# A change to a kernel

A Trainium2 kernel in raw Bass for eight cores. Each change is traced through the code before it is run; then its result is given, and at the end why.

## The inputs

From the reference program:

~~~python
kernel_name = 'mk_sandwich_d1_jaxref_1024_ff8ea4'
~~~

The reference program's inputs, by name, type and shape, before any split over the cores:

~~~text
L0_attn_x: float32 [2, 8192, 1024]
L0_attn_A_log: float32 [1024, 16]
L0_attn_W_B: float32 [16, 1024]
L0_attn_W_C: float32 [1024, 16]
L0_attn_D_skip: float32 [1024]
L0_attn_log_dt: float32 [1024]
L0_attn_W_in: float32 [2048, 1024]
L0_attn_b_in: float32 [2048]
L0_attn_W_out: float32 [1024, 1024]
L0_attn_b_out: float32 [1024]
L0_attn_ln_g: float32 [1024]
L0_attn_ln_b: float32 [1024]
L0_ffn_w1: float32 [4096, 1024]
L0_ffn_conv_w: float32 [4096, 1, 3]
L0_ffn_conv_b: float32 [4096]
L0_ffn_w2: float32 [1024, 4096]
~~~

## The kernel

This version passes the check below. Parts that the changes do not touch are left out, as marked.

~~~python
import numpy as np
import concourse.bass as bass
import concourse.mybir as mybir
from concourse.bass_utils import run_bass_kernel_spmd
F32 = mybir.dt.float32
BF16 = mybir.dt.bfloat16
F16 = mybir.dt.float16
F8 = mybir.dt.float8e4
I8 = mybir.dt.int8
AF = mybir.ActivationFunctionType
ALU = mybir.AluOpType
AXX = mybir.AxisListType.X
NB, L, D, S = 2, 8192, 1024, 16
DH = 4096
# ... lines 15 to 17 left out
KD = D // 128
KH = DH // 128
INV1024 = 1.0 / 1024.0
EPS = 1e-5
MAGIC = 1.5 * 2.0 ** 23
HALF16 = 1536.0
NT = 17
WT = 512
WX = WT + 2
NCK = 16
# ... lines 28 to 43 left out
AT_G = {42 + s: s for s in range(S)}
AT_AM = 58
# ... lines 46 to 53 stand in the diff
        self.sem = nc.alloc_semaphore(name)
        self.n = 0
        self.known = known.get(name, {})
        self.found = {}
    def up(self, *key, by=1):
        self.n += by
        self.found[key] = self.n
        self.found["end"] = self.n
        return self.sem, by
    def dma(self, *key):
        return self.up(*key, by=16)
    def at(self, *key):
        return self.sem, self.known.get(key, 1)
    def last(self):
        return self.sem, self.n
    def end(self):
        return self.sem, self.known.get("end", 1)
# ... lines 71 to 74 left out
def write_program(known):
    nc = bass.Bass("TRN2", target_bir_lowering=False)
    signals = {}
    def sig(name):
        if name not in signals:
            signals[name] = Signal(nc, name, known)
        return signals[name]
    def DT(n, sh, dt=F32, kind="ExternalInput"):
        return nc.dram_tensor(n, sh, dt, kind=kind).ap()
# ... lines 84 to 94 left out
    d_w1 = DT("w1_t", [128, KD * DH])
    d_cw = DT("conv_wb", [128, 4 * KH])
    d_w2 = DT("w2_t", [128, KH * D])
# ... lines 98 to 107 left out
    s_logat = nc.dram_tensor("s_logat", [S, D], F32).ap()
    s_xp2 = nc.dram_tensor("s_xp2", [D, TLOC], F32).ap()
# ... lines 110 to 116 stand in the diff
    sb_id = A("c_id", [128, 128], F32)
    sb_id16 = A("c_id16", [128, 128], F16)
    sb_cw = A("c_cw", [128, 4 * KH], F32)
# ... lines 120 to 122 left out
    sb_cst = A("c_cst", [128, 1], F32)
# ... lines 124 to 129 left out
    def at(name, shape, dt_, size):
        addr = place[0]
        place[0] = (addr + size + 31) // 32 * 32
        return nc.alloc_sbuf_tensor_at(name, shape, dt_, offset=addr)
# ... lines 134 to 156 left out
    sb_lat = at("f_lat", [128, 128], F32, 512)
    sb_pss = at("f_pss", [128, S], F32, 64)
# ... lines 159 to 164 stand in the diff
    sb_wr = at("f_wr", [128, 2 * D], F32, 2 * D * 4)
    sb_wh = at("f_wh", [128, 3 * D], BF16, 3 * D * 2)
# ... lines 167 to 169 left out
    sb_h = nc.alloc_sbuf_tensor_at("f_h", [128, S * 512], F32, offset=zone2)
    sb_sq = at("f_sq", [128, KD * 512], F32, KD * 512 * 4)
    sb_pk = nc.alloc_sbuf_tensor_at("f_pk", [128, 2 * 2048], F32, offset=nc.lookup_mloc(sb_sq).addr)
# ... lines 173 to 191 left out
    sb_wos = nc.alloc_sbuf_tensor_at("b_wos", [128, 4 * D], F32, offset=zone3)
# ... lines 193 to 197 left out
    sb_y4 = at("b_y4", [128, 2 * D], F32, 2 * D * 4)
    sb_cc = at("b_cc", [128, D], F32, D * 4)
# ... lines 200 to 206 stand in the diff
    sb_kbc = at("b_kbc", [128, WT], F32, WT * 4)
    place[0] = front
    sb_w1q = at("b_w1q", [128, KD * DH], F8, KD * DH)
    sb_w2q = at("b_w2q", [128, KH * D], F8, KH * D)
    sb_hq = at("b_hq", [128, KH * WT], F16, KH * WT * 2)
    sb_rbc = at("b_rbc", [128, WX], F32, WX * 4)
    place[0] = zone2
    sb_hs = at("b_hs", [128, KH * WT], F32, KH * WT * 4)
# ... lines 215 to 217 left out
    sb_h8 = at("b_h8", [128, 2 * KH * 128], I8, 2 * KH * 128)
    psum = nc.alloc_psum_tensor("psum", [128, 4096], F32).ap()
    ps = [psum[:, i * 512:(i + 1) * 512] for i in range(8)]
    psq = ps[6].bitcast(F16)
    ident, cwb, colw, xm, wct = sb_id.ap(), sb_cw.ap(), sb_colw.ap(), sb_xm.ap(), sb_wct.ap()
    la, a128, dt, c12, mg, raw = sb_la.ap(), sb_a128.ap(), sb_dt.ap(), sb_c12.ap(), sb_mg.ap(), sb_raw.ap()
    xh, xl = sb_xh.ap(), sb_xl.ap()
    ones_bc = bass.AP(sb_one.ap().tensor, 0, [[1, 128], [0, 128]])
# ... lines 226 to 228 left out
    def wscale(i):
        return colw[:, 50 + i:51 + i]
    def capd(dram_ap, off, dims):
        return bass.AP(dram_ap.tensor, off, dims)
# ... lines 233 to 259 left out
    SU_T, SU_V, SU_A, LATST = sig("setup_tensor"), sig("setup_vector"), sig("setup_scalar"), sig("logat_stored")
# ... lines 261 to 265 left out
    XTLD, XN_V, XN_A = [sig("xt_loaded0"), sig("xt_loaded1")], sig("norm_vector"), sig("norm_scalar")
    WRLD, WS_V, WS_A = [sig("wraw_loaded0"), sig("wraw_loaded1")], sig("wsplit_vector"), sig("wsplit_scalar")
    WI_T, WI_A, XZ = sig("win_tensor"), sig("win_scalar"), [sig(f"xz_stored{k}") for k in range(3)]
    LAB, P_A, G_T, G_V = [sig("logat_bc0"), sig("logat_bc1")], sig("p_scalar"), sig("g_tensor"), sig("g_vector")
    AM_T, AM_V, AMST, TOLD = sig("am_tensor"), sig("am_vector"), sig("am_stored"), sig("toep_loaded")
    Q_A, Q_T, XM_T, XM_V = sig("q_scalar"), sig("q_tensor"), sig("xmean_tensor"), sig("xmean_vector")
    XMST, XMLD, SH_T, SH_V = sig("xmean_stored"), sig("xmean_loaded"), sig("shift_tensor"), sig("shift_vector")
    WOLD, BOLD = [sig(f"wout_loaded{k}") for k in range(KD)], sig("bout_loaded")
    WO_V, WO_A = sig("wout_vector"), sig("wout_scalar")
    GXLD, GZLD, XNLD = sig("gate_x_loaded"), sig("gate_z_loaded"), [sig(f"xown_loaded{k}") for k in range(3)]
    GT_T, GT_V, GT_A = sig("gate_tensor"), sig("gate_vector"), sig("gate_scalar")
    LN_T, LN_V, LN_A, LN_G = sig("ln_tensor"), sig("ln_vector"), sig("ln_scalar"), sig("ln_gpsimd")
# ... lines 278 to 284 stand in the diff
    F_T, F_V, F_A = sig("ffn1_tensor"), sig("ffn1_vector"), sig("ffn1_scalar")
    K_T, K_V, K_A = sig("hquant_tensor"), sig("hquant_vector"), sig("hquant_scalar")
    H_T, H_V, H_A, H_G = sig("ffn2_tensor"), sig("ffn2_vector"), sig("ffn2_scalar"), sig("ffn2_gpsimd")
    OUT = [sig("out_stored0"), sig("out_stored1")]
# ... lines 289 to 303 left out
    def sync(e):
        for t, d in ((sb_vec, d_vec), (sb_wbt, d_wbt), (sb_sel, d_sel), (sb_la, d_alog), (sb_id, d_id), (sb_rev, d_rev),
                     (sb_sh1, d_sh1), (sb_i01, d_i01), (sb_pcol, d_pcol), (sb_zc, d_zc), (sb_cw, d_cw),
                     (sb_hcol, d_hcol)):
            e.dma_start(out=t.ap(), in_=d).then_inc(*CONST.dma())
        e.dma_start(out=s_am[:, 0:128], in_=d_zpad).then_inc(*AMST.dma())
        for ic in range(KD):
            e.dma_start(out=sb_nat.ap()[:, ic * D:(ic + 1) * D], in_=d_wnat[:, ic * D:(ic + 1) * D]
                        ).then_inc(*NATLD[ic].dma())
# ... lines 313 to 316 left out
        e.wait_ge(*SU_V.at("lat"))
        for dc in range(KD):
            e.dma_start(out=capd(s_logat, dc * 128, [[D, S], [1, 128]]), in_=sb_lat.ap()[dc * 16:(dc + 1) * 16, :]
                        ).then_inc(*LATST.dma())
# ... lines 321 to 323 left out
        for i, (mi, n) in enumerate(GROUPS):
# ... lines 325 to 329 left out
            e.dma_start(out=capd(s_xp2 if m < 8 else s_sz, (m % 8) * 128 * TLOC + n * TC, [[TLOC, 128], [1, TC]]),
                        in_=sb_o.ap()[:, (i % 3) * TC:(i % 3) * TC + TC]).then_inc(*XZ[i % 3].dma(i))
            if i + 1 in AT_P:
# ... lines 333 to 338 left out
                e.dma_start(out=sb_lab.ap()[:, (s % 2) * D:(s % 2) * D + D],
                            in_=capd(s_logat, s * D, [[1, 1], [0, 128], [1, D]])).then_inc(*LAB[s % 2].dma(s))
            if i == AT_AM:
                e.wait_ge(*AM_V.end())
                e.dma_start(out=s_am[:, 128:256], in_=sb_amt.ap()).then_inc(*AMST.dma())
                e.wait_ge(*AMST.end())
                e.dma_start(out=caps(sb_toep, 0, [[S * NQ, 128], [NQ, S], [1, NQ]]),
                            in_=capd(s_am, 0, [[1, 128], [256, S], [1, NQ]])).then_inc(*TOLD.dma())
# ... lines 347 to 351 left out
            if i == AT_TOEP + 1:
                e.wait_ge(*XM_V.end())
                e.dma_start(out=sb_bo.ap(), in_=d_bout).then_inc(*BOLD.dma())
                for g in range(4):
                    x = sb_xmt.ap()[32 * g:32 * g + 17, :]
                    src = bass.AP(x.tensor, x.offset + 1, [[4 * NQ, 16], [NQ, 4], [1, 128]])
                    e.dma_start(out=capd(s_xm, g * TLOC + 1, [[128, 16], [4 * TLOC, 4], [1, 128]]), in_=src
                                ).then_inc(*XMST.dma())
                    src = bass.AP(x.tensor, x.offset, [[4 * NQ, 1], [NQ, 4], [1, 1]])
                    e.dma_start(out=capd(s_xm, g * TLOC, [[1, 1], [4 * TLOC, 4], [1, 1]]), in_=src,
                                allow_slow_non_contiguous=True).then_inc(*XMST.dma())
                    src = bass.AP(x.tensor, x.offset + 16 * 4 * NQ + 1, [[4 * NQ, 1], [NQ, 4], [1, 1]])
                    e.dma_start(out=capd(s_xm, g * TLOC + TOWN + 1, [[1, 1], [4 * TLOC, 4], [1, 1]]), in_=src,
                                allow_slow_non_contiguous=True).then_inc(*XMST.dma())
                e.wait_ge(*XMST.end())
                e.dma_start(out=xm, in_=s_xm).then_inc(*XMLD.dma())
                e.dma_start(out=wct, in_=d_wct).then_inc(*WCTLD.dma())
# ... lines 369 to 374 stand in the diff
        for t in range(NT):
            w = t // 4
# ... lines 377 to 387 left out
            e.dma_start(out=capd(s_x2, t * 128 * D, [[D, h], [1, D]]),
                        in_=sb_y4.ap()[0:h, (t % 2) * D:(t % 2) * D + D]).then_inc(*X2ST[t % 2].dma(t))
            if t == 11:
                e.wait_ge(*XQST.at(1))
# ... lines 392 to 412 stand in the diff
                e.wait_ge(*H_V.at("out", t - 2))
                e.dma_start(out=capd(d_out, (t - 2) * 128 * D, [[D, 128], [1, D]]),
                            in_=sb_x2t.ap()[:, (t % 2) * D:(t % 2) * D + D]).then_inc(*OUT[t % 2].dma(t - 2))
                e.wait_ge(*OUT[t % 2].last())
            e.dma_start(out=sb_x2t.ap()[:, (t % 2) * D:(t % 2) * D + D],
                        in_=capd(s_x2, (1 + t * 128) * D, [[D, 128], [1, D]])).then_inc(*X2LD[t % 2].dma(t))
            if t in (0, 2, 6):
                w = (t + 2) // 4
                e.wait_ge(*F_T.at("mm", w, KH - 1))
                s_xqld(e, w + 1)
        for t in range(14, 16):
            e.wait_ge(*H_V.at("out", t))
            e.dma_start(out=capd(d_out, t * 128 * D, [[D, 128], [1, D]]),
                        in_=sb_x2t.ap()[:, (t % 2) * D:(t % 2) * D + D]).then_inc(*OUT[t % 2].dma(t))
# ... lines 427 to 430 left out
    def s_wout(e, k):
        if k == 0:
            e.wait_ge(*G_T.end())
        if k > 3:
            e.wait_ge(*WO_V.at("lo", k - 4))
        e.dma_start(out=wos_of(k), in_=d_wout[:, k * D:(k + 1) * D]).then_inc(*WOLD[k].dma())
    def s_xt(e, n):
        if n > 1:
            e.wait_ge(*XN_V.at("lo", n - 2, KD - 1))
        e.dma_start(out=caps(sb_xt, (n % 2) * KD * TC, [[2 * KD * TC, 128], [TC, KD], [1, TC]]),
                    in_=capd(d_xt, n * TC, [[KD * TLOC, 128], [TLOC, KD], [1, TC]])).then_inc(*XTLD[n % 2].dma(n))
    def s_win(e, mi):
        if mi > 1:
            e.wait_ge(*WS_V.at(mi - 2))
        e.dma_start(out=sb_wr.ap()[:, (mi % 2) * D:(mi % 2) * D + D], in_=d_win[MORDER[mi]]
                    ).then_inc(*WRLD[mi % 2].dma(mi))
    def s_gate(e, w):
        n, c = win_cols(w), w * WT
        e.dma_start(out=caps(sb_gx, 0, [[KD * WT, 128], [WT, KD], [1, n]]),
                    in_=capd(s_xp2, c, [[TLOC, 128], [128 * TLOC, KD], [1, n]])).then_inc(*GXLD.dma(w))
        e.dma_start(out=caps(sb_gz, 0, [[KD * WT, 128], [WT, KD], [1, n]]),
                    in_=capd(s_sz, c, [[TLOC, 128], [128 * TLOC, KD], [1, n]])).then_inc(*GZLD.dma(w))
    def s_xown(e, t):
        h = tile_rows(t)
        e.dma_start(out=sb_xn.ap()[0:h, (t % 3) * D:(t % 3) * D + D],
                    in_=capd(d_xo, t * 128 * D, [[D, h], [1, D]])).then_inc(*XNLD[t % 3].dma(t))
    def s_xqst(e, w):
        n, c = win_cols(w), w * WT
        e.wait_ge(*LN_A.at("xq", min(w * 4 + 3, 16)))
        e.dma_start(out=capd(s_xq, c, [[TLOC, 128], [128 * TLOC, KD], [1, n]]),
                    in_=caps(sb_xqs, 0, [[KD * WT, 128], [WT, KD], [1, n]])).then_inc(*XQST.dma(w))
# ... lines 462 to 464 left out
    def tensor(e):
# ... lines 466 to 477 left out
        for jc in range(KD):
            e.wait_ge(*SU_V.at("mt", jc // 4))
            e.matmul(ps[5][:, jc * RV:jc * RV + RV], sb_mt.ap()[:, jc * 128:jc * 128 + 128], sb_sel.ap(),
                     start=True, stop=True).then_inc(*SU_T.up("m"))
        e.wait_ge(*SU_V.at("mg"))
# ... lines 483 to 503 left out
        for i, (mi, n) in enumerate(GROUPS):
# ... lines 505 to 522 left out
            if i in AT_G:
                t_g(e, AT_G[i])
# ... lines 525 to 538 stand in the diff
                    g = s % 4
                    e.matmul(qbank(s)[32 * g:32 * g + 17, 0:NQ], caps(sb_u, s * NC + CPAST, [[S * NC, 128], [1, 17]]),
# ... lines 541 to 548 left out
        e.wait_ge(*WO_V.end())
        e.wait_ge(*WO_A.end())
        for t in range(NT):
# ... lines 552 to 556 left out
            for half in range(2):
                out = ps[(t % 2) * 2 + half][0:h, :]
                e.matmul(out, sb_on.ap()[:, 0:h], sb_bo2.ap()[:, half * 512:half * 512 + 512], start=True, stop=False
                         ).then_inc(*GT_T.up())
                for pi in range(3):
                    y, wo = (sb_yl if pi == 2 else sb_yh).ap(), (sb_wol if pi == 1 else sb_woh).ap()
                    for k in range(KD):
                        e.matmul(out, y[:, o + k * WT:o + k * WT + h], wo[:, k * D + half * 512:k * D + half * 512 + 512],
# ... lines 565 to 567 left out
                    t_xmc(e, w + 1, mo)
            if t > 1:
# ... lines 570 to 575 stand in the diff
            if w:
                t_ffn2(e, 4 * w - 2, 0)
            t_kred(e, w)
            if w:
                for kh in range(16):
                    t_ffn2_step(e, 4 * w - 2, 1, kh)
# ... lines 582 to 584 left out
            if w:
                for kh in range(16, KH):
                    t_ffn2_step(e, 4 * w - 2, 1, kh)
                for half in range(2):
                    t_ffn2(e, 4 * w - 1, half)
# ... lines 590 to 595 stand in the diff
        return sb_first.ap()
    def t_run(e, v):
# ... lines 598 to 672 left out
    def t_ffn1(e, w):
# ... lines 674 to 679 left out
        for mh in range(KH):
            b = ((w * 33 + mh + 1) % 2) * 2
            if w == 0 and mh % 4 == 0:
                e.wait_ge(*W1LD[mh // 4].end())
# ... lines 684 to 712 left out
    def t_ffn2(e, t, half):
        for kh in range(KH):
            t_ffn2_step(e, t, half, kh)
    def t_ffn2_step(e, t, half, kh):
        w, i = t // 4, t % 4
        if half == 0 and kh == 0:
# ... lines 719 to 731 stand in the diff
        e.wait_ge(*SU_V.last())
        e.memset(sb_first.ap()[0:1, 0:1], 1.0).then_inc(*SU_V.up())
        e.memset(sb_sq1.ap()[:, 17:18], 1.0).then_inc(*SU_V.up())
        e.memset(caps(sb_mg, 16, [[KD * 32, 128], [32, KD]]), 1.0).then_inc(*SU_V.up())
        e.wait_ge(*CONST.end())
        e.wait_ge(*SU_A.at("dt"))
        e.tensor_scalar(dt[:, 0:8], dt[:, 0:8], 1e-4, 1.0, op0=ALU.max, op1=ALU.min).then_inc(*SU_V.up("dt"))
        e.wait_ge(*SU_V.last())
        e.tensor_scalar(dt[:, 8:16], dt[:, 0:8], -1.0, None, op0=ALU.mult).then_inc(*SU_V.up())
        e.wait_ge(*SU_V.last())
        e.wait_ge(*SU_A.at("ea"))
        for dc in range(KD):
            sl = la[:, dc * 16:(dc + 1) * 16]
            e.tensor_scalar(sl, sl, dt[:, 8 + dc:9 + dc], None, op0=ALU.mult).then_inc(*SU_V.up("la"))
        e.wait_ge(*SU_A.at("abar"))
        e.tensor_scalar(la, la, 1e-8, 1.0 - 1e-8, op0=ALU.max, op1=ALU.min).then_inc(*SU_V.up("clip"))
        e.wait_ge(*SU_T.at("dtsum"))
        e.tensor_reduce(dt[:, 16:17], ps[7][:, 0:8], axis=AXX, op=ALU.add).then_inc(*SU_V.up())
        e.wait_ge(*SU_V.last())
        e.tensor_scalar(dt[:, 16:17], dt[:, 16:17], INV1024 * INV1024, None, op0=ALU.mult).then_inc(*SU_V.up())
        e.wait_ge(*SU_T.at("la"))
        e.tensor_copy(sb_lat.ap(), ps[6][:, 0:128]).then_inc(*SU_V.up("lat"))
        e.wait_ge(*SU_T.at("mt"))
        for jh in range(2):
            e.tensor_copy(sb_mt.ap()[:, jh * 512:jh * 512 + 512], ps[3 + jh]).then_inc(*SU_V.up("mt", jh))
        e.wait_ge(*SU_T.at("m"))
        for jc in range(KD):
            e.tensor_scalar(mg[:, jc * 32:jc * 32 + 16], ps[5][:, jc * RV:jc * RV + 16], dt[:, 16:17], vc("gc", jc),
                            op0=ALU.mult, op1=ALU.mult).then_inc(*SU_V.up("mg"))
        e.tensor_copy(caps(sb_m, 0, [[KD * 16, 128], [16, KD], [1, 16]]),
                      bass.AP(psum.tensor, 5 * 512, [[4096, 128], [RV, KD], [1, 16]])).then_inc(*SU_V.up("m"))
# ... lines 763 to 778 left out
        for i in range(len(GROUPS)):
# ... lines 780 to 792 left out
                v_scan(e, AT_G[i])
            if i == AT_AM:
# ... lines 795 to 810 stand in the diff
                    for g in range(4):
                        e.tensor_copy(sb_xmt.ap()[32 * g:32 * g + 17, q * NQ:q * NQ + NQ],
# ... lines 813 to 820 left out
        for t in range(NT):
# ... lines 822 to 824 left out
            e.wait_ge(*LN_A.at("x1", t))
            if t > 1:
                e.wait_ge(*LN_A.at("c", t - 2))
                e.wait_ge(*X2ST[t % 2].at(t - 2))
            e.tensor_tensor(y, pair((t % 2) * 2, h), sb_x1.ap()[0:h, b:b + D], op=ALU.add).then_inc(*LN_V.up("y4", t))
            v_stats(e, y, h, sc(MV4, 2 * t, 2)[0:h, :] if False else mv(0, t)[0:h, :], t, LN_V)
            e.tensor_scalar(sc(RS4, t)[0:h, :], mv(0, t)[0:h, 1:2], EPS, None, op0=ALU.add).then_inc(*LN_V.up())
            e.tensor_scalar(sc(NB4, t)[0:h, :], mv(0, t)[0:h, 0:1], -1.0, None, op0=ALU.mult).then_inc(*LN_V.up())
            e.wait_ge(*LN_V.last())
            e.reciprocal(sc(RS4, t)[0:h, :], sc(RS4, t)[0:h, :]).then_inc(*LN_V.up("mv4", t))
            if w < 4:
                v_gate(e, w + 1, 2 * i)
            e.wait_ge(*LN_A.at("t", t))
            e.wait_ge(*XNLD[t % 3].at(t))
            e.tensor_tensor(y, y, sb_xn.ap()[0:h, (t % 3) * D:(t % 3) * D + D], op=ALU.add).then_inc(*LN_V.up("x2", t))
            v_stats(e, y, h, mv(1, t)[0:h, :], t, LN_V)
            e.tensor_scalar(sc(KK, t)[0:h, :], mv(1, t)[0:h, 1:2], EPS, None, op0=ALU.add).then_inc(*LN_V.up())
            e.tensor_scalar(sc(NMU, t)[0:h, :], mv(1, t)[0:h, 0:1], -1.0, None, op0=ALU.mult).then_inc(*LN_V.up())
            e.wait_ge(*LN_V.last())
# ... lines 844 to 852 stand in the diff
            e.wait_ge(*LN_V.last())
            e.wait_ge(*LN_A.at("rs2", t))
# ... lines 855 to 857 left out
            e.reciprocal(sc(KR, t)[0:h, :], sc(MX, t)[0:h, :]).then_inc(*LN_V.up())
            e.wait_ge(*LN_V.last())
            e.tensor_scalar(sc(KK, t)[0:h, :], sc(KK, t)[0:h, :], sc(KR, t)[0:h, :], 127.0, op0=ALU.mult, op1=ALU.mult
# ... lines 861 to 891 stand in the diff
        e.wait_ge(*WO_V.last())
        e.tensor_tensor(sb_bo2.ap()[:, 0:D], sb_bo.ap(), sb_bo2.ap()[:, D:2 * D], op=ALU.subtract).then_inc(*WO_V.up())
        e.wait_ge(*WO_V.last())
        e.tensor_copy(sb_bo2.ap()[0:1, 0:D], sb_bo2.ap()[0:1, D:2 * D]).then_inc(*WO_V.up())
# ... lines 896 to 906 left out
    def v_cols(e, c0, c1, key):
# ... lines 908 to 917 left out
        e.tensor_scalar(c(V1), c(VAR), EPS, None, op0=ALU.add).then_inc(*CO_V.up())
        e.wait_ge(*CO_V.last())
        e.reciprocal(c(V1), c(V1)).then_inc(*CO_V.up("i1", key))
# ... lines 921 to 923 left out
        e.tensor_scalar(c(V2), c(VAR2), EPS, None, op0=ALU.add).then_inc(*CO_V.up())
        e.wait_ge(*CO_V.last())
        e.reciprocal(c(V2), c(V2)).then_inc(*CO_V.up("i2", key))
# ... lines 927 to 931 left out
    def v_u(e):
# ... lines 933 to 943 left out
        e.tensor_tensor(u, u, r, op=ALU.add).then_inc(*CO_V.up())
# ... lines 945 to 947 left out
        e.tensor_tensor(u, u, r, op=ALU.add).then_inc(*CO_V.up("u"))
# ... lines 949 to 958 left out
    def v_norm(e, n):
        e.wait_ge(*XTLD[n % 2].at(n))
        e.wait_ge(*AB_A.at(n))
        for k in range(KD + 1):
# ... lines 963 to 968 left out
            if k:
                o = (k - 1) * TLOC + n * TC
                e.wait_ge(*XN_A.at(n, k - 1))
                e.scalar_tensor_tensor(xl[:, o:o + TC], xt_of(n, k - 1), vc("bc", k - 1), xh[:, o:o + TC],
                                       op0=ALU.add, op1=ALU.subtract).then_inc(*XN_V.up("lo", n, k - 1))
    def v_scan(e, s):
# ... lines 975 to 978 left out
                      caps(sb_a128, s, [[128, 128], [16, KD], [0, 63]])).then_inc(*G_V.up())
        e.wait_ge(*G_V.last())
# ... lines 981 to 990 stand in the diff
        for j in range(2):
# ... lines 992 to 1017 left out
    def ev_of(w, mh):
        o = ((w * KH + mh) % 3) * WX
# ... lines 1020 to 1022 left out
    def v_ffn1(e, w):
        for g in range(KH + 3):
# ... lines 1025 to 1027 left out
                v_ffn2_out(e, 4 * (w - 2) + 3)
            if w and g == 22:
# ... lines 1030 to 1035 stand in the diff
                if g == 0:
                    e.wait_ge(*F_A.at("rbc", w))
                e.tensor_tensor(ev_of(w, g), psum[:, b * 512 + 255:b * 512 + 255 + WX], sb_rbc.ap(), op=ALU.mult
                                ).then_inc(*F_V.up("ev", w, g))
            if 1 <= g <= KH:
                m, x = g - 1, ev_of(w, g - 1)
                e.wait_ge(*F_A.at("tap0", w, m))
                e.scalar_tensor_tensor(hs_of(m), x[:, 1:1 + WT], cwb[:, m * 3 + 1:m * 3 + 2], hs_of(m),
                                       op0=ALU.mult, op1=ALU.add).then_inc(*F_V.up())
                e.wait_ge(*F_V.last())
                e.scalar_tensor_tensor(hs_of(m), x[:, 2:2 + WT], cwb[:, m * 3 + 2:m * 3 + 3], hs_of(m),
                                       op0=ALU.mult, op1=ALU.add).then_inc(*F_V.up("conv", w, m))
# ... lines 1048 to 1054 left out
    def v_acc(e, w, m):
        e.wait_ge(*F_A.at("abs", w, m))
# ... lines 1057 to 1059 left out
    def v_hquant(e, w):
# ... lines 1061 to 1064 left out
        e.tensor_reduce(am, ps[kbank(w)].rearrange("p (a b) -> p a b", a=4), axis=AXX, op=ALU.max).then_inc(*K_V.up())
# ... lines 1066 to 1068 left out
        e.reciprocal(k, m).then_inc(*K_V.up())
        e.tensor_scalar(i2, m, wscale(2), 1.0 / 127.0, op0=ALU.mult, op1=ALU.mult).then_inc(*K_V.up())
# ... lines 1071 to 1076 left out
        for i in range(4):
# ... lines 1078 to 1081 left out
            for half in range(2):
                e.tensor_tensor(h8_of(i, half), hs_slice(i, half),
                                bass.AP(sb_kbc.ap().tensor, i * 128, [[WT, 128], [0, 16], [1, 128]]), op=ALU.mult
                                ).then_inc(*K_V.up("hk", w, i, half))
# ... lines 1086 to 1098 left out
        for half in range(2):
# ... lines 1100 to 1109 left out
    def v_ffn2_out(e, t):
# ... lines 1111 to 1114 left out
        e.scalar_tensor_tensor(x, pair(b), rs, x, op0=ALU.mult, op1=ALU.add).then_inc(*H_V.up("stt", t))
        H_V.found[("out", t)] = H_V.n
    def scalar(e):
# ... lines 1118 to 1121 left out
        e.wait_ge(*SU_V.at("la"))
        e.activation(la, la, AF.Exp).then_inc(*SU_A.up("abar"))
        e.wait_ge(*SU_V.at("clip"))
        e.activation(la, la, AF.Ln).then_inc(*SU_A.up("ln"))
        e.wait_ge(*SU_A.last())
        e.activation(a128, la, AF.Exp, scale=128.0).then_inc(*SU_A.up("a128"))
# ... lines 1128 to 1136 left out
        for i, (mi, n) in enumerate(GROUPS):
# ... lines 1138 to 1155 left out
            if i in AT_P:
                s = AT_P[i]
                e.wait_ge(*LAB[s % 2].at(s))
                if s > 1:
                    e.wait_ge(*G_T.at(s - 2))
# ... lines 1161 to 1167 stand in the diff
                e.activation(sb_woh.ap()[:, k * D:(k + 1) * D], wos_of(k), AF.Copy).then_inc(*WO_A.up("hi", k))
            if i in AT_Q:
                q, h = AT_Q[i]
                for d4 in range(4):
                    for g in range(4):
# ... lines 1173 to 1176 left out
                        e.activation(sb_q2.ap()[:, (n8 % 8) * NQ:(n8 % 8) * NQ + NQ], sb_i01.ap(), AF.Exp,
                                     scale=la[:, k:k + 1]).then_inc(*Q_A.up(n8))
# ... lines 1179 to 1184 left out
        for t in range(NT):
# ... lines 1186 to 1190 left out
            e.activation(sc(RS4, t)[0:h, :], sc(RS4, t)[0:h, :], AF.Sqrt).then_inc(*LN_A.up())
            e.wait_ge(*LN_A.last())
            e.activation(sc(NB4, t)[0:h, :], sc(NB4, t)[0:h, :], AF.Copy, scale=sc(RS4, t)[0:h, :]).then_inc(*LN_A.up())
            e.wait_ge(*LN_A.last())
            e.activation(y, y, AF.Identity, scale=sc(RS4, t)[0:h, :], bias=sc(NB4, t)[0:h, :]).then_inc(*LN_A.up("t", t))
            if w < 4:
                a_gatehi(e, w + 1, 2 * i)
            e.wait_ge(*LN_V.at("nmu", t))
# ... lines 1199 to 1206 stand in the diff
            if t > 2:
                e.wait_ge(*LN_T.at("xq", t - 3))
            e.activation(sb_q.ap()[0:h, (t % 3) * D:(t % 3) * D + D], cc, AF.Copy, scale=sc(KK, t)[0:h, :], bias=HALF16
                         ).then_inc(*LN_A.up("q", t))
# ... lines 1211 to 1215 left out
            a_hquant(e, w)
        for half in range(2):
# ... lines 1218 to 1228 stand in the diff
        e.wait_ge(*XRLD[v % 2].at(v))
        for h in range(2):
# ... lines 1231 to 1253 left out
    def a_xhi(e, n):
        for k in range(KD):
# ... lines 1256 to 1267 stand in the diff
        if t > 1:
            e.wait_ge(*LN_V.at("y4", t - 2))
        e.activation(sb_x1.ap()[0:h, b:b + D], sb_xn.ap()[0:h, (t % 3) * D:(t % 3) * D + D], AF.Identity,
                     scale=sb_xc.ap()[0:h, t:t + 1], bias=sb_xc.ap()[0:h, NT + t:NT + t + 1]).then_inc(*LN_A.up("x1", t))
# ... lines 1272 to 1279 left out
    def a_xq(e, t):
        h, o = tile_rows(t), (t % 4) * 128
        e.wait_ge(*LN_T.at("xq", t))
        if t % 4 == 0 and t:
            e.wait_ge(*XQST.at(t // 4 - 1))
        e.activation(caps(sb_xqs, o, [[KD * WT, 128], [WT, KD], [1, h]]),
                     bass.AP(psq.tensor, psq.offset, [[8192, 128], [128, KD], [1, h]]), AF.Copy, bias=-HALF16
                     ).then_inc(*LN_A.up("xq", t))
# ... lines 1288 to 1296 stand in the diff
            if w and g == 22:
# ... lines 1298 to 1303 stand in the diff
                e.wait_ge(*F_V.at("ev", w, g))
                if w and g == 0:
                    e.wait_ge(*K_V.at("hk", w - 1, 3, 1))
                e.activation(hs_of(g), ev_of(w, g)[:, 0:WT], AF.Copy, scale=cwb[:, g * 3:g * 3 + 1]
                             ).then_inc(*F_A.up("tap0", w, g))
            if g:
                e.wait_ge(*F_V.at("conv", w, g - 1))
                e.activation(hs_of(g - 1), hs_of(g - 1), AF.Silu, bias=cwb[:, 96 + g - 1:97 + g - 1]
                             ).then_inc(*F_A.up("silu", w, g - 1))
            if g and g % 2 == 0:
# ... lines 1314 to 1319 left out
                e.activation((sb_acc if g == 2 else sb_abs).ap(), hs_of(g - 2, 2), AF.Abs
                             ).then_inc(*F_A.up("abs", w, g - 2))
    def a_hquant(e, w):
# ... lines 1323 to 1330 left out
        if w == 0:
            e.wait_ge(*XQST.end())
# ... lines 1333 to 1337 left out
    def a_hcast(e, w, i, half):
        if w:
            e.wait_ge(*H_T.at("mm", 4 * (w - 1) + i, 1))
        e.wait_ge(*K_V.at("hk", w, i, half))
        o = i * KH * 128 + half * 16 * 128
        e.activation(sb_hq.ap()[:, o:o + 2048], sb_h8.ap()[:, (i % 2) * KH * 128 + half * 2048:
                                                         (i % 2) * KH * 128 + half * 2048 + 2048], AF.Copy
                     ).then_inc(*K_A.up("hq", w, i, half))
    def a_ffn2(e, t):
# ... lines 1347 to 1352 left out
        e.activation(rs, rs, AF.Copy, scale=fcol(w, 3, i, 1)).then_inc(*H_A.up())
        e.wait_ge(*H_A.last())
        e.activation(nb, nb, AF.Copy, scale=rs).then_inc(*H_A.up())
        e.wait_ge(*H_A.last())
        e.wait_ge(*X2LD[t % 2].at(t))
        e.activation(x, x, AF.Identity, bias=hcolumn(t, 1)).then_inc(*H_A.up("x", t))
    def gpsimd(e):
        for v in range(len(RUNS)):
            c0, c1 = RUNS[v]
            n = (c1 - c0) * 128
            if v > 1:
# ... lines 1364 to 1390 stand in the diff
        block.vector(vector)
        block.scalar(scalar)
        block.gpsimd(gpsimd)
    return nc, {name: s.found for name, s in signals.items()}
# ... lines 1395 to 1434 left out
    for core in range(8):
# ... lines 1436 to 1461 left out
    for core in range(8):
# ... lines 1463 to 1465 left out
~~~

## The check

Each version is built for the chip and then run in the instruction-level simulator with its race detector on. The run must end, and the outputs must be finite and agree with the reference within bounds. A version can fail by a data race, a semaphore race, a deadlock, NaN or inf, wrong values, a read of memory that it has not written, or a refusal by the build. The simulator fills memory that was never written with NaN and refuses most reads of bytes that still belong to an earlier tile.

## Change 1, to the kernel above

~~~diff
--- before.py
+++ after.py
@@ -46,8 +46,9 @@
 AT_Q = {59 + j: (j // 2, j % 2) for j in range(8)}
 AT_QM = {60 + j: (j // 2, j % 2) for j in range(8)}
 AT_TOEP = 69
-AT_ABS = {36 + c: c for c in range(2 * NCK)}
-AT_WSUM = 70
+AT_ABS = {36 + c: c for c in range(NCK)}
+AT_WSUM = 52
+AT_TERN = {54 + c: c for c in range(NCK)}
 AT_WOUT = {70 + k: k for k in range(KD)}
 class Signal:
     def __init__(self, nc, name, known):
@@ -110,7 +111,7 @@
     s_sz = nc.dram_tensor("s_sz", [D, TLOC], F32).ap()
     s_x2 = nc.dram_tensor("s_x2", [TLOC, D], F32).ap()
     s_xq = nc.dram_tensor("s_xq", [D, TLOC], F16).ap()
-    s_wq = nc.dram_tensor("s_wq", [128, 2 * NCK * 2048], F8).ap()
+    s_wq = nc.dram_tensor("s_wq", [128, NCK * 2048], F8).ap()
     s_am = nc.dram_tensor("s_am", [S, 256], F32).ap()
     s_xm = nc.dram_tensor("s_xm", [S, TLOC], F32).ap()
     A = nc.alloc_sbuf_tensor
@@ -159,6 +160,7 @@
     sb_amt = at("f_amt", [16, 128], F32, 512)
     sb_raw = at("f_raw", [128, NC * RV], F32, NC * RV * 4)
     sb_col = at("f_col", [128, 12 * NC], F32, 12 * NC * 4)
+    sb_wq8 = nc.alloc_sbuf_tensor_at("f_wq8", [128, 2 * 2048], F8, offset=nc.lookup_mloc(sb_raw).addr)
     sb_xh = at("f_xh", [128, KD * TLOC], BF16, KD * TLOC * 2)
     sb_xl = at("f_xl", [128, KD * TLOC], BF16, KD * TLOC * 2)
     sb_nat = nc.alloc_sbuf_tensor_at("f_nat", [128, KD * D], F32, offset=nc.lookup_mloc(sb_xl).addr)
@@ -200,7 +202,6 @@
     sb_q = at("b_q", [128, 3 * D], F16, 3 * D * 2)
     sb_xqs = at("b_xqs", [128, KD * WT], F16, KD * WT * 2)
     sb_wck = at("b_wck", [128, 2 * 2048], F32, 2 * 2048 * 4)
-    sb_wq8 = at("b_wq8", [128, 2 * 2048], F8, 2 * 2048)
     place[0] = base
     sb_ev = at("b_ev", [128, 3 * WX], F32, 3 * WX * 4)
     sb_acc = at("b_acc", [128, 2 * WT], F32, 2 * WT * 4)
@@ -278,7 +279,7 @@
     X2ST, XQST = [sig("x2_stored0"), sig("x2_stored1")], sig("xq_stored")
     PKLD = [sig("wabs_loaded0"), sig("wabs_loaded1")]
     WQST = [sig("wq_stored0"), sig("wq_stored1")]
-    W1LD, W2LD = [sig(f"w1q_loaded{k}") for k in range(8)], [sig(f"w2q_loaded{k}") for k in range(4)]
+    W1LD = [sig(f"w1q_loaded{k}") for k in range(8)]
     WCKLD = [sig("wquant_loaded0"), sig("wquant_loaded1")]
     QW_T, QW_V, QW_A = sig("wquant_tensor"), sig("wquant_vector"), sig("wquant_scalar")
     XQLD, X2LD = [sig("xq_loaded0"), sig("xq_loaded1")], [sig("x2res_loaded0"), sig("x2res_loaded1")]
@@ -369,6 +370,8 @@
         for k in range(3):
             e.wait_ge(*XZ[k].end())
         e.wait_ge(*XMLD.end())
+        for k in range(2):
+            e.wait_ge(*WQST[k].end())
         s_gate(e, 0)
         for t in range(2):
             s_xown(e, t)
@@ -392,21 +395,14 @@
                 s_xqld(e, 0)
             if t == 15:
                 e.wait_ge(*GT_V.at("lo", 4, KD - 1))
-                for k in range(2):
-                    e.wait_ge(*WQST[k].at(14 + k))
                 for j in range(8):
                     e.dma_start(out=caps(sb_w1q, j * 512, [[KD * DH, 128], [DH, KD], [1, 512]]),
-                                in_=capd(s_wq, j * 512, [[2 * NCK * 2048, 128], [DH, KD], [1, 512]])).then_inc(*W1LD[j].dma())
+                                in_=capd(s_wq, j * 512, [[NCK * 2048, 128], [DH, KD], [1, 512]])).then_inc(*W1LD[j].dma())
         s_xqst(e, 3)
         s_xqst(e, 4)
-        e.wait_ge(*LN_A.at("q", 16))
+        e.wait_ge(*XQST.end())
         for k in range(2):
             e.wait_ge(*X2ST[k].end())
-            e.wait_ge(*WQST[k].end())
-        for j in range(4):
-            e.dma_start(out=sb_w2q.ap()[:, j * 8192:(j + 1) * 8192], in_=s_wq[:, 32768 + j * 8192:32768 + (j + 1) * 8192]
-                        ).then_inc(*W2LD[j].dma())
-        e.wait_ge(*XQST.end())
         e.wait_ge(*GT_T.end())
         for t in range(16):
             if t > 1:
@@ -525,14 +521,12 @@
             if i == AT_AM:
                 e.wait_ge(*P_A.end())
                 e.wait_ge(*CH_V.end())
+                e.wait_ge(*QW_V.at("scale", 1))
                 e.transpose(ps[5][0:16, 0:128], sb_pss.ap(), ident).then_inc(*AM_T.up())
             if i in AT_QM:
                 t_q(e, *AT_QM[i])
             if i == AT_WSUM:
-                e.wait_ge(*QW_V.at("sum", 2))
-                for wi in (1, 2):
-                    e.matmul(ps[5][:, 498 + wi:499 + wi], ones_bc, colw[:, wi:wi + 1], start=True, stop=True
-                             ).then_inc(*QW_T.up("sum"))
+                t_wsum(e, 1)
             if i == AT_TOEP:
                 e.wait_ge(*TOLD.end())
                 for s in range(S):
@@ -570,6 +564,7 @@
                 t_xqt(e, t - 2)
         for t in (15, 16):
             t_xqt(e, t)
+        t_wsum(e, 2)
         e.wait_ge(*LN_A.at("xq", 16))
         for w in range(4):
             t_ffn1(e, w)
@@ -590,6 +585,9 @@
         for t in range(12, 16):
             for half in range(2):
                 t_ffn2(e, t, half)
+    def t_wsum(e, wi):
+        e.wait_ge(*QW_V.at("sum", wi))
+        e.matmul(ps[5][:, 498 + wi:499 + wi], ones_bc, colw[:, wi:wi + 1], start=True, stop=True).then_inc(*QW_T.up("sum", wi))
     def qbank(s):
         return ps[(3, 4, 6, 7)[s // 4]]
     def col_first():
@@ -719,13 +717,14 @@
             e.wait_ge(*K_A.at("hq", w, i, 1))
             if t > 1:
                 e.wait_ge(*H_V.at("stt", t - 2))
-        if t == 0 and half == 0 and kh % 8 == 0:
-            e.wait_ge(*W2LD[kh // 8].end())
+        if t == 0 and half == 0 and kh % 2 == 0:
+            e.wait_ge(*QW_A.at("tern2", kh // 2))
         e.matmul(ps[4 + (t % 2) * 2 + half], sb_hq.ap()[:, i * KH * 128 + kh * 128:i * KH * 128 + kh * 128 + 128],
                  sb_w2q.ap()[:, kh * D + half * 512:kh * D + half * 512 + 512],
                  start=kh == 0, stop=kh == KH - 1).then_inc(*H_T.up("mm", t, half))
     def vector(e):
         e.memset(sb_one.ap(), 1.0).then_inc(*SU_V.up())
+        e.memset(sb_cst.ap()[:, 0:1], -MAGIC).then_inc(*SU_V.up())
         e.memset(mg, 0.0).then_inc(*SU_V.up())
         e.memset(sb_sq1.ap(), 0.0).then_inc(*SU_V.up())
         e.memset(sb_first.ap(), 0.0).then_inc(*SU_V.up())
@@ -795,16 +794,16 @@
                 e.wait_ge(*AM_T.end())
                 e.tensor_copy(sb_amt.ap(), ps[5][0:16, 0:128]).then_inc(*AM_V.up())
             if i == AT_WSUM:
-                v_wscales(e)
+                v_wsum(e, 1)
+                v_wscales(e, 1)
+            if i in AT_TERN:
+                c = AT_TERN[i]
+                e.wait_ge(*PKLD[c % 2].at(NCK + c))
+                e.tensor_scalar(pk_of(c), pk_of(c), wscale(1), MAGIC, op0=ALU.mult, op1=ALU.add).then_inc(*QW_V.up("tern", c))
             if i in AT_WOUT:
                 v_wout(e, AT_WOUT[i])
             if i == AT_TOEP + 9:
                 v_bout(e)
-            if i == AT_TOEP - 1:
-                for wi in (1, 2):
-                    e.wait_ge(*QW_A.at("abs", wi))
-                    e.tensor_reduce(colw[:, wi:wi + 1], colw[:, 16 * wi:16 * wi + 16], axis=AXX, op=ALU.add
-                                    ).then_inc(*QW_V.up("sum", wi))
             if i == AT_TOEP:
                 e.wait_ge(*XM_T.end())
                 for q in range(4):
@@ -844,9 +843,6 @@
             e.reciprocal(sc(KK, t)[0:h, :], sc(KK, t)[0:h, :]).then_inc(*LN_V.up("nmu", t))
             if w < 4:
                 v_gatelo(e, w + 1, 2 * i)
-            if t < 16:
-                v_wtern(e, 2 * t)
-                v_wtern(e, 2 * t + 1)
             e.wait_ge(*LN_A.at("c", t))
             e.tensor_reduce(sc(AM, t)[0:h, :], sb_cc.ap()[0:h, :], axis=AXX, op=ALU.max, apply_absolute_value=True
                             ).then_inc(*LN_V.up())
@@ -861,31 +857,36 @@
                             ).then_inc(*LN_V.up("k", t))
             e.tensor_scalar(sc(RC, t)[0:h, :], sc(MX, t)[0:h, :], sb_hcol.ap()[0:h, t:t + 1], 1.0 / 127.0,
                             op0=ALU.mult, op1=ALU.mult).then_inc(*LN_V.up("rc", t))
+        v_wsum(e, 2)
         e.wait_ge(*LN_V.last())
         e.wait_ge(*QW_V.last())
         e.tensor_scalar(sc(RC, 0, 16), sc(RC, 0, 16), wscale(0), None, op0=ALU.mult).then_inc(*F_V.up())
         e.tensor_scalar(sc(RC, 16)[0:2, :], sc(RC, 16)[0:2, :], wscale(0)[0:2, :], None, op0=ALU.mult
                         ).then_inc(*F_V.up("rc"))
+        v_wscales(e, 2)
         for w in range(4):
             v_ffn1(e, w)
             v_hquant(e, w)
         for t in range(11, 16):
             v_ffn2(e, t)
-    def v_wscales(e):
-        e.wait_ge(*QW_T.at("sum"))
-        for wi in (1, 2):
-            si, sw = wscale(2 * wi - 2), wscale(2 * wi - 1)
-            e.tensor_scalar(si, ps[5][:, 498 + wi:499 + wi], 1.0 / (DH * D), 1e-5, op0=ALU.mult, op1=ALU.max
-                            ).then_inc(*QW_V.up())
-            e.wait_ge(*QW_V.last())
-            e.reciprocal(sw, si).then_inc(*QW_V.up("scale"))
+    def v_wsum(e, wi):
+        e.wait_ge(*QW_A.at("abs", wi))
+        e.tensor_reduce(colw[:, wi:wi + 1], colw[:, 16 * wi:16 * wi + 16], axis=AXX, op=ALU.add
+                        ).then_inc(*QW_V.up("sum", wi))
+    def v_wscales(e, wi):
+        e.wait_ge(*QW_T.at("sum", wi))
+        si, sw = wscale(2 * wi - 2), wscale(2 * wi - 1)
+        e.tensor_scalar(si, ps[5][:, 498 + wi:499 + wi], 1.0 / (DH * D), 1e-5, op0=ALU.mult, op1=ALU.max
+                        ).then_inc(*QW_V.up())
+        e.wait_ge(*QW_V.last())
+        e.reciprocal(sw, si).then_inc(*QW_V.up("scale", wi))
+        e.wait_ge(*QW_V.last())
     def v_wout(e, k):
         e.wait_ge(*WO_A.at("hi", k))
         e.tensor_tensor(sb_wol.ap()[:, k * D:(k + 1) * D], wos_of(k), sb_woh.ap()[:, k * D:(k + 1) * D], op=ALU.subtract
                         ).then_inc(*WO_V.up("lo", k))
     def v_bout(e):
         e.memset(sb_on.ap(), 1.0).then_inc(*WO_V.up())
-        e.memset(sb_cst.ap()[:, 0:1], -MAGIC).then_inc(*WO_V.up())
         e.tensor_copy(sb_id16.ap(), ident).then_inc(*WO_V.up())
         e.wait_ge(*BOLD.end())
         e.tensor_copy(sb_bo2.ap()[:, D:2 * D], sb_bo.ap()).then_inc(*WO_V.up())
@@ -981,10 +982,10 @@
         e.wait_ge(*G_T.at(s))
         e.tensor_tensor_scan(sb_h.ap()[:, s * 512:s * 512 + 512], cf, ps[6 + s % 2], 0.0, op0=ALU.mult, op1=ALU.add
                              ).then_inc(*G_V.up(s))
-    def v_wtern(e, c):
-        ck = sb_wck.ap()[:, (c % 2) * 2048:(c % 2) * 2048 + 2048]
-        e.wait_ge(*WCKLD[c % 2].at(c))
-        e.tensor_scalar(ck, ck, wscale(1 if c < NCK else 3), MAGIC, op0=ALU.mult, op1=ALU.add).then_inc(*QW_V.up("tern", c))
+    def pk_of(c):
+        return sb_pk.ap()[:, (c % 2) * 2048:(c % 2) * 2048 + 2048]
+    def wck_of(c):
+        return sb_wck.ap()[:, (c % 2) * 2048:(c % 2) * 2048 + 2048]
     def mv(which, t):
         return sb_mv.ap()[:, which * 40 + 2 * t:which * 40 + 2 * t + 2]
     def v_stats(e, y, h, dest, t, sg):
@@ -1030,6 +1031,11 @@
                 v_ffn2_stats(e, 4 * (w - 1))
             if w and g == 24:
                 v_ffn2_out(e, 4 * (w - 1))
+            if w == 0 and g % 2 == 0 and g < KH:
+                c = g // 2
+                e.wait_ge(*WCKLD[c % 2].at(NCK + c))
+                e.tensor_scalar(wck_of(c), wck_of(c), wscale(3), MAGIC, op0=ALU.mult, op1=ALU.add
+                                ).then_inc(*QW_V.up("tern2", c))
             if g < KH:
                 b = ((w * 33 + g + 1) % 2) * 2
                 e.wait_ge(*F_T.at("mm", w, g))
@@ -1161,7 +1167,16 @@
                 e.activation(sb_p.ap()[:, (s % 2) * D:(s % 2) * D + D], sb_lab.ap()[:, (s % 2) * D:(s % 2) * D + D], AF.Exp,
                              scale=sb_pcol.ap(), accum_out=sb_pss.ap()[:, s:s + 1]).then_inc(*P_A.up(s))
             if i in AT_ABS:
-                a_wabs(e, AT_ABS[i])
+                c = AT_ABS[i]
+                e.wait_ge(*PKLD[c % 2].at(c))
+                a_wabs(e, 1, c, pk_of(c))
+            if i in AT_TERN:
+                c = AT_TERN[i]
+                e.wait_ge(*QW_V.at("tern", c))
+                if c > 1:
+                    e.wait_ge(*WQST[c % 2].at(c - 2))
+                e.activation(sb_wq8.ap()[:, (c % 2) * 2048:(c % 2) * 2048 + 2048], pk_of(c), AF.Sign,
+                             bias=sb_cst.ap()[:, 0:1], saturate=False).then_inc(*QW_A.up("tern", c))
             if i in AT_WOUT:
                 k = AT_WOUT[i]
                 e.wait_ge(*WOLD[k].end())
@@ -1199,8 +1214,8 @@
             e.activation(sc(KK, t)[0:h, :], sc(KK, t)[0:h, :], AF.Sqrt).then_inc(*LN_A.up("rs2", t))
             e.activation(cc, y, AF.Identity, bias=sc(NMU, t)[0:h, :]).then_inc(*LN_A.up("c", t))
             if t < 16:
-                for c in (2 * t, 2 * t + 1):
-                    a_wtern(e, c)
+                e.wait_ge(*WCKLD[t % 2].at(t))
+                a_wabs(e, 2, t, wck_of(t))
             if t > 1:
                 a_xq(e, t - 2)
             e.wait_ge(*LN_V.at("k", t))
@@ -1218,11 +1233,9 @@
             a_hcast(e, 3, 3, half)
         for t in range(11, 16):
             a_ffn2(e, t)
-    def a_wabs(e, c):
-        ck = sb_pk.ap()[:, (c % 2) * 2048:(c % 2) * 2048 + 2048]
-        e.wait_ge(*PKLD[c % 2].at(c))
-        e.activation(ck, ck, AF.Abs, accum_out=colw[:, 16 + c:17 + c]).then_inc(*QW_A.up("absc", c))
-        QW_A.found[("abs", 1 + c // NCK)] = QW_A.n
+    def a_wabs(e, wi, c, ck):
+        e.activation(ck, ck, AF.Abs, accum_out=colw[:, 16 * wi + c:16 * wi + c + 1]).then_inc(*QW_A.up("absc", wi, c))
+        QW_A.found[("abs", wi)] = QW_A.n
     def a_sq(e, v):
         c0, c1 = RUNS[v]
         n = (c1 - c0) * 128
@@ -1256,12 +1269,6 @@
             e.wait_ge(*XN_V.at("x", n, k))
             e.activation(xh[:, k * TLOC + n * TC:k * TLOC + n * TC + TC], xt_of(n, k), AF.Identity, bias=vc("bc", k)
                          ).then_inc(*XN_A.up(n, k))
-    def a_wtern(e, c):
-        e.wait_ge(*QW_V.at("tern", c))
-        if c > 1:
-            e.wait_ge(*WQST[c % 2].at(c - 2))
-        e.activation(sb_wq8.ap()[:, (c % 2) * 2048:(c % 2) * 2048 + 2048], sb_wck.ap()[:, (c % 2) * 2048:(c % 2) * 2048 + 2048],
-                     AF.Sign, bias=sb_cst.ap()[:, 0:1], saturate=False).then_inc(*QW_A.up("tern", c))
     def a_x1(e, t):
         h, b = tile_rows(t), (t % 2) * D
         e.wait_ge(*XNLD[t % 3].at(t))
@@ -1288,9 +1295,6 @@
     def a_rbc(e, w):
         b = (w * 33 % 2) * 2
         e.wait_ge(*F_T.at("rbc", w))
-        if w == 0:
-            e.wait_ge(*WQST[0].end())
-            e.wait_ge(*WQST[1].end())
         e.activation(sb_rbc.ap(), psum[:, b * 512 + 255:b * 512 + 255 + WX], AF.Copy).then_inc(*F_A.up("rbc", w))
     def a_ffn1(e, w):
         for g in range(KH + 1):
@@ -1298,6 +1302,14 @@
                 a_ffn2(e, 4 * (w - 1))
             if w > 1 and g == 1:
                 a_ffn2(e, 4 * (w - 2) + 3)
+            if w == 0 and g % 2 == 0 and g < KH:
+                c = g // 2
+                e.wait_ge(*QW_V.at("tern2", c))
+                if c == 0:
+                    for k in range(2):
+                        e.wait_ge(*X2ST[k].end())
+                e.activation(sb_w2q.ap()[:, c * 2048:c * 2048 + 2048], wck_of(c), AF.Sign, bias=sb_cst.ap()[:, 0:1],
+                             saturate=False).then_inc(*QW_A.up("tern2", c))
             if w and g in (3, 5):
                 a_hcast(e, w - 1, 3, g // 4)
             if g < KH:
@@ -1364,27 +1376,29 @@
                 e.wait_ge(*RN_T.at("sq", v - 2, 1))
             e.dma_start(out=caps(sb_xr, (v % 2) * KD * 512, [[2 * KD * 512, 128], [512, KD], [1, n]]),
                         in_=capd(d_xr, c0 * 128, [[KD * NC * 128, 128], [NC * 128, KD], [1, n]])).then_inc(*XRLD[v % 2].dma(v))
-        for c in range(2 * NCK):
-            if c > 1:
-                e.wait_ge(*QW_A.at("absc", c - 2))
-            else:
+        for c in range(2 * NCK + 1):
+            if c < 2:
                 e.wait_ge(*RN_T.end())
-            e.dma_start(out=sb_pk.ap()[:, (c % 2) * 2048:(c % 2) * 2048 + 2048], in_=wchunk(c)).then_inc(*PKLD[c % 2].dma(c))
+            elif c < NCK + 2:
+                e.wait_ge(*QW_A.at("absc", 1, c - 2))
+            elif c < 2 * NCK:
+                e.wait_ge(*QW_A.at("tern", c - NCK - 2))
+            if c < 2 * NCK:
+                e.dma_start(out=pk_of(c), in_=d_w1[:, (c % NCK) * 2048:(c % NCK) * 2048 + 2048]).then_inc(*PKLD[c % 2].dma(c))
+            if c > NCK:
+                s = c - NCK - 1
+                e.wait_ge(*QW_A.at("tern", s))
+                e.dma_start(out=s_wq[:, s * 2048:s * 2048 + 2048], in_=sb_wq8.ap()[:, (s % 2) * 2048:(s % 2) * 2048 + 2048]
+                            ).then_inc(*WQST[s % 2].dma(s))
         for k in range(3):
             e.wait_ge(*XZ[k].end())
         e.wait_ge(*XMLD.end())
-        for c in range(2 * NCK + 1):
-            if c < 2 * NCK:
-                if c > 1:
-                    e.wait_ge(*QW_A.at("tern", c - 2))
-                e.dma_start(out=sb_wck.ap()[:, (c % 2) * 2048:(c % 2) * 2048 + 2048], in_=wchunk(c)
-                            ).then_inc(*WCKLD[c % 2].dma(c))
-            if c:
-                e.wait_ge(*QW_A.at("tern", c - 1))
-                e.dma_start(out=s_wq[:, (c - 1) * 2048:c * 2048], in_=sb_wq8.ap()[:, ((c - 1) % 2) * 2048:((c - 1) % 2) * 2048 + 2048]
-                            ).then_inc(*WQST[(c - 1) % 2].dma(c - 1))
-    def wchunk(c):
-        return (d_w1 if c < NCK else d_w2)[:, (c % NCK) * 2048:(c % NCK) * 2048 + 2048]
+        for c in range(2 * NCK):
+            if 1 < c < NCK + 2:
+                e.wait_ge(*QW_A.at("absc", 2, c - 2))
+            elif c > 1:
+                e.wait_ge(*QW_A.at("tern2", c - NCK - 2))
+            e.dma_start(out=wck_of(c), in_=d_w2[:, (c % NCK) * 2048:(c % NCK) * 2048 + 2048]).then_inc(*WCKLD[c % 2].dma(c))
     with nc.Block() as block:
         block.sync(sync)
         block.tensor(tensor)
~~~

### Trace

1. Hunks in order.
- Schedule: `AT_ABS` covers groups 36..51, `AT_WSUM` is 52, `AT_TERN` covers 54..69.
- `s_wq` halves to 32768 columns. `sb_wq8` moves onto the bytes of `sb_raw`. `W2LD` goes.
- Sync: waits for both `WQST` ends before `s_gate(e, 0)`. The `WQST` wait at t 15 and the w2q loads go.
- Tensor: `t_wsum` at 52 and after the last `t_xqt`, in bank 5 columns 499 and 500. The AM transpose gains a wait. `t_ffn2_step` waits on `tern2`.
- Vector: `sb_cst` memset moves to setup. w1 ternary runs in the group loop, w2 sum after the LN loop, w2 ternary in `v_ffn1` w 0.
- Scalar: w1 Abs and Sign in groups, w2 Abs per LN tile, w2 Sign into `sb_w2q` in `a_ffn1` w 0. `a_rbc` loses two waits.
- GpSimd: two new load loops.

2. Can the new pk loop overwrite a chunk still in use? Slot is c % 2.
- c=0,1 wait `RN_T.end()`; c=2 waits absc 0.
- c=16 waits absc 14 and c=17 waits absc 15.
- c=18 waits `QW_A.at("tern", 0)`, and the slot's previous occupant, chunk 16, is ternary chunk 0.
- c=31 waits tern 13, the index of chunk 29.

Each reload therefore waits for the Scalar instruction that last read its slot, and from c=18 on that one waited for the Vector pass. Chunks 16..31 reload w1 through `c % NCK`, so the in-place Abs does not spoil the ternary input.

3. Stores of wq8: c=17 stores s=0 after tern 0, c=18 stores s=1, c=32 stores s=15. Scalar's tern 2 waits `WQST[0].at(0)`, issued in iteration 17, and needs load 18, which waits only tern 0. Tern 1 needs load 17, issued before GpSimd waits tern 0. No cycle forms. Tern 15 sits at group 69, inside a loop that runs past `AT_WOUT` 77.

4. Group 52 across engines. Scalar's last w1 Abs is at 51. Vector first does `v_scan` 10, which needs `G_T.at(10)`; Tensor issues `t_g` before the `AT_WSUM` branch. Vector then raises `("sum", 1)`, Tensor matmuls, Vector waits `QW_T.at("sum", 1)`. That handshake ends. `v_wscales` closes with `e.wait_ge(*QW_V.last())`, so the tern pass at 54 reads a finished `wscale(1)`, column 51.

5. Bank 5 at group 52. The PSUM page of the Trainium skill says any two engines on one bank and quadrant collide, and that a `start` matmul clears the bits of the whole bank there. The next printed writer of bank 5 is the AM transpose at 58, which now waits `QW_V.at("scale", 1)`, raised after Vector's bank 5 read. The scans use banks 6 and 7. The setup readers printed are Vector instructions ahead of the sum in its queue. What the CH stage does in bank 5, if anything, is left out; no conflict can be shown.

6. `sb_wq8` on `sb_raw` takes 4096 bytes. `sb_raw` takes NC*RV*4; `mg` and `m` take 16 columns from a stride of RV, and the scan has 64 steps per block (512 over KD = 8), so 64*16*4 = 4096 is already enough if NC is at least 64, as the scan suggests. Its readers sit largely in left-out lines of the column stage, ahead of group 54. For later tenants of those bytes, the first gate load is held by the added `WQST[k].end()` waits. Buffers filled at groups 70..78 have unprinted addresses; `sb_raw` is followed by `f_xh` and `f_xl`, still live then, so a large tenant there is not plausible.

7. `sb_cst` is now set in setup, and Scalar reads it first at 54 after waiting on a much later Vector instruction and on SU_V. The bytes are written under that name before the read. Scalar's bias is a [128,1] fp32 operand, legal.

8. w1 use. Removing the t 15 `WQST` wait leaves sync's earlier wait for both ends, in the same queue. The row stride `NCK * 2048` = 32768 = KD*DH matches the new tensor.

9. w2 Abs: at tile t Scalar waits `WCKLD[t % 2].at(t)` and accumulates into column 32+t, so 32..47. GpSimd's c=2 waits absc 0, c=16 waits absc 14, c=17 waits absc 15, c=18 waits tern2 0, c=31 waits tern2 13. Slots match. After the LN loop Vector sums columns 32..47, Tensor runs `t_wsum(e, 2)` after its transposes, and `v_wscales(e, 2)` fills columns 52 and 53 before `v_ffn1`. Neither side waits on work queued behind it.

10. w2 ternary, w 0. At g=0 Vector passes chunk 0 before its `ev` work; Scalar then waits `tern2` 0 and the X2ST ends, whose stores are issued by sync without any FFN dependency. Middle, g=16: c=8 uses load 24, which waited tern2 6. Last, g=30: c=15 uses load 31, which waited tern2 13. Tensor at t 0, half 0, waits `tern2` kh//2 at even kh; chunk c holds kh 2c and 2c+1. Half 1 comes after all 16 waits.

11. Does anything in FFN w 0 land on live `sb_wck`? Before, wck was dead by `a_rbc`; now it is read to g=30. `sb_rbc`, `sb_ev`, `sb_hs` and `sb_w2q` are written meanwhile. `sb_hq` is written only after `a_ffn1(0)` and behind `a_hcast`'s wait for Vector's `hk`, so an overlap there is harmless. wck follows q (6144) and xqs (8192). The removed `WQST` wait in `a_rbc` suits an overlap with the old wq8, directly after wck. If w2q ends at q, hq spans the next 32768 bytes and wck ends at 30720, leaving rbc clear of it. The starting addresses are left out, so the exact margin cannot be formed; this stays open.

12. Earlier tenants under `sb_w2q`. The old load waited `LN_A.at("q", 16)` and X2ST. `a_xq` waits `LN_T.at("xq", 16)`, whose transposes waited for q 16, so Scalar's own LN reads are complete; its tern2 wait covers Vector's LN reads, and X2ST is waited at c==0. The gate matmuls are covered because the last tile's sum had to precede q 16.

13. Weighing. No printed line yields a certain fault; waits, slots and keys match at first, middle and last trips. The riskiest access is the read of `sb_wck` through g=30 beside FFN writes, closed only by a layout inference; next is bank 5 at 52, closed toward AM by `QW_V.at("scale", 1)`. Should it fail, a data race over wck would be the likely form. The forecast is a pass.

Verdict before the run: it passes the check (chance of passing: 69 in 100).

### Result

The version passed the check. It also gave the right result on a Trainium2 chip.

## Why change 1 passed

A near version failed with a data race:

~~~text
RaceCondition: Single-core race (core 0)
WRITE(b_gx_95) without proper synchronization with prior op READ(f_wq8_67) that updates wq_stored0 to 128, but this WRITE only waited on wq_stored0 >= 112. Both are SDMA packets (numbered per (queue, engine) ring, over the whole run, in the order their producers registered them): prior is packets on SWDGE queue 0 (qPoolDynamic) engines 0,1,2,3,4,5,6,7,8,9,10,11,12,13,14,15 (#63 on engine 0); current is packets on HWDGE queue of SP (qSPDynamicHW) engines 0,1,2,3,4,5,6,7,8,9,10,11,12,13,14,15 (#171 on engine 0): different DMA queues, and nothing but a waited semaphore orders packets across queue [cut]
[cut]
~~~

From that version to this one:

~~~diff
--- before.py
+++ after.py
@@ -371,4 +371,6 @@
             e.wait_ge(*XZ[k].end())
         e.wait_ge(*XMLD.end())
+        for k in range(2):
+            e.wait_ge(*WQST[k].end())
         s_gate(e, 0)
         for t in range(2):
@@ -394,6 +396,4 @@
             if t == 15:
                 e.wait_ge(*GT_V.at("lo", 4, KD - 1))
-                for k in range(2):
-                    e.wait_ge(*WQST[k].end())
                 for j in range(8):
                     e.dma_start(out=caps(sb_w1q, j * 512, [[KD * DH, 128], [DH, KD], [1, 512]]),
~~~

The easiest break is the reuse of the `sb_wq8` bytes. That tile now sits on `sb_raw`, and GpSimd's stores to `s_wq` read it late. The message shows that the first gate load writes bytes which those stores still read.

Slot 0 takes the eight even stores, s = 0 to 14, so `wq_stored0` ends at 8 × 16 = 128. The near version's gate write was ordered only after 112, seven stores. That is likely the count Scalar waits for before ternary chunk 14, `WQST[c % 2].at(c - 2)`, reaching sync through other semaphores. The message names the read that takes the count to 128, which is the last even store, s = 14.

The near version did wait for `WQST[k].end()`, but at `t == 15`, long after `s_gate(e, 0)`. This version has that wait directly before `s_gate(e, 0)`, for both signals. The later w1 loads stand in the same sync program after it, so they stay covered.

The deciding rule is in the message: between DMA queues "nothing but a waited semaphore orders packets". The Trainium skill's DMA page agrees that only the full count shows a DMA has finished. The wait cannot block forever, because GpSimd issues all sixteen stores ahead of its w2 loads, and what they wait for needs nothing that sync issues after this wait.

The trace in hindsight. The forecast was right. Step 6 decided it: "the first gate load is held by the added `WQST[k].end()` waits". The near run's message confirms that line. Step 13 then ranked `sb_wck` and bank 5 as the riskiest places and did not return to the gate load, so the real risk was closed but underrated.

Step 6's "`sb_raw` is followed by `f_xh` and `f_xl`" omits `sb_col`, which stands between them; its remark on buffers filled at groups 70..78 is a guess. Step 5 on the CH stage, step 6 on the `sb_raw` readers and size, and step 11 on the layout rest on left-out lines. The pass settles those doubts for the simulator, and the chip run gave the right result.

To carry over. When a staging tile moves onto bytes that a later DMA load on another queue will overwrite, check that the load's own queue has waited, itself or through other semaphores, for the full count of every DMA reading the tile, and that it has done so before the first such load.
